# A change to a kernel

A Trainium2 kernel in raw Bass. Each change is traced through the code before it is run; then its result is given, and at the end why.

## The inputs

From the reference program:

~~~python
kernel_name = 'mk_gnn_resnorm_d2_gnn_r32_d7b6f4'
~~~

The reference program's inputs, by name, type and shape:

~~~text
x: float32 [3125, 64]
src: int32 [100000]
dst: int32 [100000]
edge_attr_16: float32 [100000, 16]
L0_gnn_W_att: float32 [64, 16]
L0_gnn_W_i: float32 [64, 64]
L0_gnn_b_i: float32 [64]
L0_gnn_W_j: float32 [64, 64]
L0_gnn_b_j: float32 [64]
L0_gnn_W_v: float32 [64, 64]
L0_gnn_b_v: float32 [64]
L0_gnn_res_dense_W: float32 [3, 64, 64]
L0_gnn_res_dense_b: float32 [3, 64]
L0_gnn_res_res_W: float32 [3, 64, 64]
L0_gnn_res_res_b: float32 [3, 64]
L0_gnn_gate: float32 [64]
L1_gnn_l1_wq: float32 [64, 128]
L1_gnn_l1_bq: float32 [128]
L1_gnn_l1_wk: float32 [64, 128]
L1_gnn_l1_bk: float32 [128]
L1_gnn_l1_wv: float32 [64, 128]
L1_gnn_l1_bv: float32 [128]
L1_gnn_l1_ws: float32 [64, 64]
L1_gnn_l1_bs: float32 [64]
L1_gnn_l2_wq: float32 [64, 128]
L1_gnn_l2_bq: float32 [128]
L1_gnn_l2_wk: float32 [64, 128]
L1_gnn_l2_bk: float32 [128]
L1_gnn_l2_wv: float32 [64, 128]
L1_gnn_l2_bv: float32 [128]
L1_gnn_l2_ws: float32 [64, 64]
L1_gnn_l2_bs: float32 [64]
~~~

## The kernel

This version passes the check below. Parts that the changes do not touch are left out, as marked.

~~~python
from contextlib import ExitStack
import concourse.bass as bass
from concourse import mybir
N = 3125
E = 100000
F = 64
R = 16
P = 125
NT = N // P
EJ = E // P
G = 8
NG = EJ // G
# ... lines 13 to 24 stand in the diff
HEADS = 2
EXP_LN_SET = 6
VW = F + 1
ATT = NC * NT
def build(nc, x, src, dst, edge_attr, W_att, W_i, b_i, W_j, b_j, W_v, b_v, rd_W, rd_b, rr_W, rr_b, gate,
# ... lines 30 to 33 left out
    ALU = mybir.AluOpType
    ACT = mybir.ActivationFunctionType
    AX = mybir.AxisListType.X
    layers = [(wq1, bq1, wk1, bk1, wv1, bv1, ws1, bs1), (wq2, bq2, wk2, bk2, wv2, bv2, ws2, bs2)]
# ... lines 38 to 44 stand in the diff
        def sb(name, cols, dt=f32):
            return ctx.enter_context(nc.sbuf_tensor(name, [128, cols], dt))
        sems = {}
        def sem(name):
# ... lines 49 to 55 stand in the diff
        SKt = sb("skip_nodes", NT * F)
        hTt = sb("h_features", ND)
# ... lines 58 to 64 stand in the diff
        qct = sb("q_chunk", D)
        WL = sb("layer_weights", 2 * (128 + 128 + 192))
        BC = sb("bias_columns", 12)
        ident = sb("identity", 128)
        identh = sb("identity16", 128, f16)
        small = sb("small", 192)
        halfc = sb("half_column", 1)
        kh = sb("keys16", 2 * G, f16)
        PS = ctx.enter_context(nc.psum_tensor("PS", [128, 8, 512], f32))
        def grid(t, a, off=0, b=None, parts=128):
            return t[0:parts, off:off + a * b].rearrange("p (a b) -> p a b", b=b)
        X = Xt[0:P, :].rearrange("p (j h f) -> p j h f", h=2, f=F)
        X1 = grid(X1t, NT, 0, F, P)
        H = grid(Ht, NT, 0, F, P)
        SK = grid(SKt, NT, 0, F, P)
        BD = grid(SKt, 9, 0, 128)
        BDraw = grid(T, 9, 0, 128)
        xT2 = O1t[:, 0:HC]
        M = kTt[:, 0:HC]
        Z = qTt[:, 0:HC]
        LG = Vt[:, 0:HC]
        XA = hTt[:, 0:HC]
# ... lines 87 to 93 stand in the diff
            return at[0] - n
        o = take(EJ)
        src_i = T[0:P, o:o + EJ].bitcast(i32)
        o = take(EJ)
        dst_i = T[0:P, o:o + EJ].bitcast(i32)
        SelS = grid(T, G, take(G * P), P, P)
        SelD = grid(T, G, take(G * P), P, P)
        SelP = grid(T, G, take(G * P), P, P)
        tmpP = grid(T, G, take(G * P), P, P)
        tmpS = grid(T, G, take(G * P), P, P)
        gx = [T[0:P, o:o + G * F] for o in (take(G * F), take(G * F))]
        msg = grid(T, G, take(G * F), F, P)
        cm = [T[0:P, o:o + G * F] for o in (take(G * F), take(G * F))]
        f8 = [T[0:P, o:o + G * R] for o in (take(G * R), take(G * R))]
        o = take(P)
        fT = T[:, o:o + P]
        o = take(G * F)
        Wblk = T[:, o:o + G * F]
        o = take(P)
        low = T[0:P, o:o + P]
        o = take(R)
# ... lines 115 to 125 stand in the diff
        sidx = [col(G).bitcast(i32) for _ in range(2)]
        cidx = [col(G).bitcast(i32) for _ in range(2)]
        cnt = [col(G) for _ in range(2)]
        trash_i = col(2).bitcast(i32)
        trash = col(2)
# ... lines 131 to 147 stand in the diff
        lnsum, lnvar = T[0:P, 9000:9000 + NT], T[0:P, 9100:9100 + NT]
        lnsq = grid(T, NT, 10000, F, P)
        def wq_(l):
            return WL[0:F + 1, l * 448:l * 448 + 128]
        def wk_(l):
            return WL[0:F + 1, l * 448 + 128:l * 448 + 256]
        def wv_(l):
            return WL[0:F + 1, l * 448 + 256:l * 448 + 448]
        pairs = [PS[:, 0:3, 0:500], PS[:, 3:4, 0:P]]
        block_at = [PS[:, j // 4, (j % 4) * P:(j % 4 + 1) * P] for j in range(HALF)]
        node_at = [PS[0:P, j // 4, (j % 4) * 128:(j % 4 + 1) * 128] for j in range(HALF)]
        lin5 = PS[:, 0:5, 0:LC]
        def five(v):
            return v.rearrange("p (a b) -> p a b", a=5)
# ... lines 162 to 168 stand in the diff
            for h in range(2):
                q = slice(64 * h, 64 * h + 64)
                for i, w in enumerate((W_i, W_j, W_v)):
                    sp.dma_start(BDraw[q, i, q], w).then_inc(sem("weights_loaded"), 16)
                for i, w in ((3, rd_W), (6, rr_W)):
                    sp.dma_start(BDraw[q, i:i + 3, q], w.rearrange("k g f -> g k f")).then_inc(sem("weights_loaded"), 16)
                for i, b in enumerate((b_i, b_j, b_v, gate)):
                    sp.dma_start(BC[q, i:i + 1], b.rearrange("(f o) -> f o", o=1)).then_inc(sem("weights_loaded"), 16)
                for i, b in ((4, rd_b), (7, rr_b)):
                    sp.dma_start(BC[q, i:i + 3], b.rearrange("k f -> f k")).then_inc(sem("weights_loaded"), 16)
            sp.dma_start(Watt, W_att).then_inc(sem("watt_loaded"), 16)
            sp.dma_start(src_i, src.rearrange("(p j) -> p j", p=P)).then_inc(sem("edges_loaded"), 16)
            sp.dma_start(dst_i, dst.rearrange("(p j) -> p j", p=P)).then_inc(sem("edges_loaded"), 16)
            for l, (wq, bq, wk, bk, wv, bv, ws, bs) in enumerate(layers):
                for w, b, dest in ((wq, bq, wq_(l)), (wk, bk, wk_(l)), (wv, bv, wv_(l)[:, 0:128]), (ws, bs, wv_(l)[:, 128:192])):
                    sp.dma_start(dest[0:F, :], w).then_inc(sem("layer_weights"), 16)
                    sp.dma_start(dest[F:F + 1, :], b.rearrange("(o f) -> o f", o=1)).then_inc(sem("layer_weights"), 16)
            sp.wait_ge(sem("fills_set"), 2)
            for u in range(ACCS):
                sp.dma_start(acc_dram[u].rearrange("(p t) f -> p (t f)", p=P), zero_tile).then_inc(sem("sums_cleared"), 16)
            for t in range(NT):
# ... lines 190 to 196 stand in the diff
                sp.dma_start(Wblk[R * j:R * j + R, F * j:F * j + F], WattT).then_inc(sem("wblk_ready"), 16)
            fe = edge_attr.rearrange("(p j) r -> p (j r)", p=P)
            def load_f(g, u, first):
                if not first:
                    sp.wait_ge(sem("fT_in_psum"), g - 1)
                sp.dma_start(f8[u], fe[:, bass.ds(g * (G * R), G * R)]).then_inc(sem(f"f_loaded{u}"), 16)
            for u in range(2):
                load_f(u, u, True)
            with sp.Fori(1, NG // 2) as k:
                for u in range(2):
# ... lines 207 to 228 stand in the diff
            nc.gpsimd.memset(BDraw, 0.0).then_inc(sem("bd_zeroed"), 1)
            nc.gpsimd.memset(ident[:, :], 0.0).then_inc(sem("ident_zeroed"), 1)
            pool.wait_ge(sem("ident_zeroed"), 1)
            nc.gpsimd.affine_select(out=ident[:, :], in_=ident[:, :], compare_op=ALU.not_equal, fill=1.0, base=0,
                                    pattern=[[-1, 128]], channel_multiplier=1).then_inc(sem("ident_ready"), 1)
            nc.gpsimd.memset(zero_tile, 0.0).then_inc(sem("fills_set"), 1)
            nc.gpsimd.memset(cfill, -0.5).then_inc(sem("fills_set"), 1)
# ... lines 236 to 240 left out
            nc.gpsimd.iota(trash_i[:, 0:1], pattern=[[0, 1]], base=N, channel_multiplier=1).then_inc(sem("trash_iota"), 1)
            nc.gpsimd.iota(trash_i[:, 1:2], pattern=[[0, 1]], base=N * ND, channel_multiplier=1).then_inc(sem("trash_iota"), 1)
            def settled():
                pool.sem_inc(sem("pool_waited"), 1)
# ... lines 245 to 259 left out
            def group(g, u, gathers, scatters):
# ... lines 261 to 265 left out
                settled()
# ... lines 267 to 271 left out
            pool.wait_ge(sem("xj_stored"), 16)
# ... lines 273 to 278 left out
            with pool.Fori(2, NG // 2) as k:
                for u in range(2):
                    group(2 * k + u, u, True, True)
# ... lines 282 to 296 stand in the diff
            def load_exp_ln():
                act.add_instruction(mybir.InstLoadActFuncSet(name=nc.get_next_instruction_name(), engine=mybir.EngineType.Activation, act_func_set_id=EXP_LN_SET, ins=[], outs=[]))
            load_exp_ln()
            def ssp(z):
# ... lines 301 to 305 left out
                nc.scalar.activation(LG, LG, ACT.Exp, scale=-1.0).then_inc(sem("ssp_exp"), 1)
                act.wait_ge(sem("ssp_exp"), k + 1)
                nc.scalar.activation(LG, LG, ACT.Ln, scale=0.5, bias=halfc[:, :]).then_inc(sem("ssp_ln"), 1)
# ... lines 309 to 315 left out
            nc.scalar.activation(xT2[:, 0:1500].rearrange("p (a b) -> p a b", a=3), pairs[0], ACT.Copy).then_inc(sem("xT_copied"), 1)
            nc.scalar.activation(xT2[:, 1500:HC].rearrange("p (a b) -> p a b", a=1), pairs[1], ACT.Copy).then_inc(sem("xT_copied"), 1)
# ... lines 318 to 321 left out
            nc.scalar.activation(BD[:, 0:8, :].rearrange("p (a b) c -> p a (b c)", a=2), PS[:, 4:6, :], ACT.Copy).then_inc(sem("bd_ready"), 1)
            nc.scalar.activation(BD[:, 8, :], PS[:, 6, 0:128], ACT.Copy).then_inc(sem("bd_ready"), 1)
            act.wait_ge(sem("watt_in_psum"), 1)
            nc.scalar.activation(WattT, PS[0:R, 7, 0:F], ACT.Copy).then_inc(sem("wattT_copied"), 1)
# ... lines 326 to 328 left out
            for h in range(2):
                nc.scalar.activation(XJn[:, HALF * h:HALF * h + 12, :].rearrange("p (a b) f -> p a b f", a=3),
                                     PS[0:P, 0:3, :].rearrange("p a (b h f) -> p a b h f", h=2, f=F)[:, :, :, h, :],
                                     ACT.Copy).then_inc(sem("xj_part"), 1)
                nc.scalar.activation(XJn[:, HALF * h + 12, :], PS[0:P, 3, F * h:F * h + F], ACT.Copy).then_inc(sem("xj_part"), 1)
            act.wait_ge(sem("xj_part"), 4)
            act.sem_inc(sem("xj_nodes"), 1)
            lin_bias(0)
            ssp(Z)
            def edge_group(g, u, first):
                act.wait_ge(sem("fT_in_psum"), g + 1)
                act.wait_ge(sem("g_in_psum"), g)
                nc.scalar.activation(fT, PS[:, 4, 0:P], ACT.Copy).then_inc(sem("fT_copied"), 1)
# ... lines 342 to 345 left out
                nc.scalar.activation(cm[u], PS[0:P, 6, :], ACT.Copy).then_inc(sem("combined"), 1)
# ... lines 347 to 359 left out
            for h in range(2):
                nc.scalar.activation(H[:, HALF * h:HALF * h + 12, :].rearrange("p (a b) f -> p a b f", a=3),
                                     PS[0:P, 0:3, :].rearrange("p a (b h f) -> p a b h f", h=2, f=F)[:, :, :, h, :],
                                     ACT.Copy).then_inc(sem("y_nodes"), 1)
            nc.scalar.activation(H[:, 12, :], PS[0:P, 3, 0:F], ACT.Copy).then_inc(sem("y_nodes"), 1)
            def ln_act(k):
                act.wait_ge(sem("ln_centered"), k + 1)
                nc.scalar.activation(lnsq, H, ACT.Square).then_inc(sem("ln_squared"), 1)
                act.wait_ge(sem("ln_var"), k + 1)
                nc.scalar.activation(lnvar, lnvar, ACT.Sqrt).then_inc(sem("ln_std"), 1)
# ... lines 370 to 430 stand in the diff
            ssp_n, lin_n = [0], [0]
            def ssp(z, dest):
                ssp_n[0] += 1
                dve.wait_ge(sem("ssp_ln"), ssp_n[0])
                nc.vector.scalar_tensor_tensor(dest, z, 0.0, LG, ALU.max, ALU.add).then_inc(sem("ssp_done"), 1)
            chain = [0]
            def link(ins):
                chain[0] += 1
                ins.then_inc(sem("vector_chain"), 1)
# ... lines 440 to 443 left out
            nc.vector.tensor_copy(identh[:, :], ident[:, :]).then_inc(sem("ident16_ready"), 1)
# ... lines 445 to 448 left out
            def stage(g, u):
                sl = bass.ds(g * G, G)
                nc.vector.tensor_copy(srcf, src_i[:, sl]).then_inc(sem("keys_copied"), 1)
                nc.vector.tensor_copy(dstf, dst_i[:, sl]).then_inc(sem("keys_copied"), 1)
                nc.vector.tensor_copy(dcur[u], dst_i[:, sl]).then_inc(sem("keys_copied"), 1)
                nc.vector.tensor_scalar(srch, src_i[:, sl], float(-(N // 2)), None, ALU.add).then_inc(sem("keys_copied"), 1)
                nc.vector.tensor_scalar(dsth, dst_i[:, sl], float(-(N // 2)), None, ALU.add).then_inc(sem("keys_copied"), 1)
                dve.wait_ge(sem("keys_copied"), 5 * g + 5)
                dve.sem_inc(sem("staged"), 1)
            def compute(g, u, k, first, last):
# ... lines 459 to 467 left out
                nc.vector.tensor_tensor(SelP, SelS, SelD, ALU.mult).then_inc(sem("pairs"), 1)
                lowb = low.unsqueeze(1).to_broadcast([P, G, P])
                nc.vector.tensor_tensor(tmpS, SelS, lowb, ALU.mult).then_inc(sem("before_s"), 1)
                dve.wait_ge(sem("pairs"), g + 1)
                nc.vector.tensor_tensor(tmpP, SelP, lowb, ALU.mult).then_inc(sem("before_p"), 1)
# ... lines 473 to 476 left out
                nc.vector.tensor_reduce(cnt[u], SelP, AX, ALU.add).then_inc(sem("counted"), 1)
                dve.wait_ge(sem("before_s"), g + 1)
                nc.vector.tensor_reduce(preS, tmpS, AX, ALU.add).then_inc(sem("earlier"), 1)
                dve.wait_ge(sem("before_p"), g + 1)
                nc.vector.tensor_reduce(preP, tmpP, AX, ALU.add).then_inc(sem("earlier"), 1)
                nc.vector.scalar_tensor_tensor(base, srcf, float(ND), dstf, ALU.mult, ALU.add).then_inc(sem("cells"), 1)
                nc.vector.tensor_scalar(tS, srcf, -1.0, trash[:, 0:1], ALU.mult, ALU.add).then_inc(sem("to_trash"), 1)
                dve.wait_ge(sem("cells"), g + 1)
                nc.vector.tensor_scalar(tC, base, -1.0, trash[:, 1:2], ALU.mult, ALU.add).then_inc(sem("to_trash"), 1)
                dve.wait_ge(sem("to_trash"), 2 * g + 2)
                dve.wait_ge(sem("earlier"), 2 * g + 2)
                nc.vector.scalar_tensor_tensor(tS, preS, 0.0, tS, ALU.is_gt, ALU.mult).then_inc(sem("moved"), 1)
                nc.vector.scalar_tensor_tensor(tC, preP, 0.0, tC, ALU.is_gt, ALU.mult).then_inc(sem("moved"), 1)
# ... lines 490 to 494 left out
                dve.sem_inc(sem("indexed"), 1)
# ... lines 496 to 499 left out
                nc.vector.tensor_tensor(msg.rearrange("p a b -> p (a b)"), gx[u], PS[0:P, 5, :], ALU.mult).then_inc(sem("messages"), 1)
# ... lines 501 to 514 left out
            for u in range(1, ACCS - 1):
                dve.wait_ge(sem(f"sums_loaded{u}"), 16)
                link(nc.vector.tensor_tensor(ACC[0], ACC[0], ACC[u], ALU.add))
            dve.wait_ge(sem(f"sums_loaded{ACCS - 1}"), 16)
            nc.vector.tensor_tensor(AGG[:, :, 0, :], ACC[0][:, 0:HALF, :], ACC[ACCS - 1][:, 0:HALF, :], ALU.add).then_inc(sem("pad_zeroed"), 1)
            nc.vector.tensor_tensor(AGG[:, 0:NT - HALF, 1, :], ACC[0][:, HALF:NT, :], ACC[ACCS - 1][:, HALF:NT, :], ALU.add).then_inc(sem("pad_zeroed"), 1)
            dve.wait_ge(sem("pad_zeroed"), 4)
            dve.sem_inc(sem("sums_ready"), 1)
            dve.wait_ge(sem("sum_blocks"), 1)
            nc.vector.tensor_tensor(M[:, 0:1500].rearrange("p (a b) -> p a b", a=3), M[:, 0:1500].rearrange("p (a b) -> p a b", a=3),
                                    pairs[0], ALU.add).then_inc(sem("m_part"), 1)
            nc.vector.tensor_tensor(M[:, 1500:HC], M[:, 1500:HC], PS[:, 3, 0:P], ALU.add).then_inc(sem("m_part"), 1)
            dve.wait_ge(sem("m_part"), 2)
            dve.sem_inc(sem("m_updated"), 1)
            lin_n[0] = 2
            for k in range(3):
# ... lines 531 to 533 left out
                nc.vector.scalar_tensor_tensor(five(M), lin5, BC[:, 7 + k:8 + k], five(M), ALU.add, ALU.add).then_inc(sem("res_added"), 1)
                dve.wait_ge(sem("res_added"), k + 1)
                dve.sem_inc(sem("lin_used"), 1)
                dve.sem_inc(sem("m_updated"), 1)
            ssp(M, XA)
            dve.wait_ge(sem("lin_used"), 9)
            link(nc.vector.scalar_tensor_tensor(Z, xT2, BC[:, 3:4], Z, ALU.mult, ALU.add))
            nc.vector.tensor_tensor(Z, Z, xT2, ALU.add).then_inc(sem("y_ready"), 1)
            def layernorm(k, dest):
                link(nc.vector.tensor_reduce(lnsum, H, AX, ALU.add))
                link(nc.vector.tensor_scalar(lnsum, lnsum, 1.0 / F, None, ALU.mult))
                nc.vector.tensor_tensor(H, H, lnsum.unsqueeze(2).to_broadcast([P, NT, F]), ALU.subtract).then_inc(sem("ln_centered"), 1)
                dve.wait_ge(sem("ln_squared"), k + 1)
                link(nc.vector.tensor_reduce(lnvar, lnsq, AX, ALU.add))
                nc.vector.tensor_scalar(lnvar, lnvar, 1.0 / F, 1e-5, ALU.mult, ALU.add).then_inc(sem("ln_var"), 1)
                dve.wait_ge(sem("ln_std"), k + 1)
                link(nc.vector.reciprocal(lnvar, lnvar))
                return nc.vector.tensor_tensor(dest, H, lnvar.unsqueeze(2).to_broadcast([P, NT, F]), ALU.mult)
# ... lines 552 to 559 stand in the diff
                    nc.vector.memset(V[:, :, h, F:F + 1], 1.0).then_inc(sem("ones_set"), 1)
                for b in range(13):
                    n = min(2, NT - 2 * b)
                    dve.wait_ge(sem("v_in_psum"), 13 * l + b + 1)
                    pv = PS[0:P, 2 + b % 4, 0:n * 192].rearrange("p (t c) -> p t c", t=n)
# ... lines 565 to 612 stand in the diff
                                             rec.rearrange("p t h -> p (t h)").unsqueeze(2).to_broadcast([P, NT * HEADS, F]), ALU.mult))
                link(nc.vector.tensor_tensor(H, att4[:, :, 0, :], att4[:, :, 1, :], ALU.add))
                ins = nc.vector.scalar_tensor_tensor(H, H, 0.5, SK, ALU.mult, ALU.add)
                if l == 0:
                    link(ins)
                    dve.sem_inc(sem("h_ready"), 1)
                else:
                    link(ins)
            link(nc.vector.tensor_tensor(H, H, X1, ALU.add))
            layernorm(1, H).then_inc(sem("result_ready"), 1)
        @block.tensor
        def _(pe):
            lin_n = [0]
            def lin(w, v):
                pe.wait_ge(sem("lin_used"), lin_n[0])
                lin_n[0] += 1
                for a in range(5):
                    ins = nc.tensor.matmul(PS[:, a, 0:LC], BD[:, w, :], v[:, a * LC:(a + 1) * LC], start=True, stop=True)
                ins.then_inc(sem("lin_done"), 1)
# ... lines 632 to 634 left out
            def to_features(a, name):
                for j in range(HALF):
                    ins = nc.tensor.transpose(block_at[j], a[:, j, :, :].rearrange("p h f -> p (h f)"), ident[0:P, 0:P])
                ins.then_inc(sem(name), 1)
            def to_nodes(a, name):
                for j in range(HALF):
                    ins = nc.tensor.transpose(node_at[j], a[:, j * P:(j + 1) * P], ident[:, :])
                ins.then_inc(sem(name), 1)
            to_features(X, "x_blocks")
            pe.wait_ge(sem("weights_loaded"), 16 * 22)
            for i in range(9):
                ins = nc.tensor.transpose(PS[:, 4 + i // 4, (i % 4) * 128:(i % 4 + 1) * 128], BDraw[:, i, :], ident[:, :])
            ins.then_inc(sem("bd_in_psum"), 1)
            pe.wait_ge(sem("watt_loaded"), 16)
            nc.tensor.transpose(PS[0:R, 7, 0:F], Watt, ident[0:F, 0:F]).then_inc(sem("watt_in_psum"), 1)
# ... lines 650 to 659 left out
            def edge_group(g, u, k):
                pe.wait_ge(sem("staged"), g + 1)
                pe.wait_ge(sem("matched"), 4 * g)
                for key, bank in ((srch, 0), (dsth, 2)):
                    for s in range(G):
                        ins = nc.tensor.matmul(PS[0:P, bank + s // 4, (s % 4) * P:(s % 4 + 1) * P],
                                               key[:, s:s + 1].to_broadcast([P, P]), identh[0:P, 0:P], start=True, stop=True)
                ins.then_inc(sem("keys_in_psum"), 1)
                pe.wait_ge(sem(f"f_loaded{u}"), 16 * (k + 1))
                pe.wait_ge(sem("fT_copied"), g)
                nc.tensor.transpose(PS[:, 4, 0:P], f8[u], ident[0:P, 0:P]).then_inc(sem("fT_in_psum"), 1)
# ... lines 671 to 676 left out
                for s in range(G):
                    ins = nc.tensor.matmul(PS[0:P, 6, s * F:(s + 1) * F], SelS[:, s, :], msg[:, s, :], start=True, stop=True)
                ins.then_inc(sem("comb_in_psum"), 1)
# ... lines 680 to 697 left out
            for l in range(2):
                Hin = X1 if l == 0 else H
                pe.wait_ge(sem("h_ready"), l + 1)
                for b in range(7):
                    n = min(4, NT - 4 * b)
                    for t in range(n):
# ... lines 704 to 783 stand in the diff
    import numpy as _np
    import concourse.bacc as _bacc
    from concourse import mybir as _mybir
# ... lines 787 to 789 left out
    for name in _INS:
        a = _np.ascontiguousarray(inputs[name])
        arrays[f"in_{name}_dram"] = a
        args.append(nc.dram_tensor(f"in_{name}_dram", a.shape, _mybir.dt.from_np(a.dtype), kind="ExternalInput").ap())
    for i, (shape, dtype) in enumerate(_OUTS):
        dt = _mybir.dt.from_np(_np.dtype(dtype))
        args.append(nc.dram_tensor(f"out_{i}_dram", shape, dt, kind="ExternalOutput").ap())
# ... lines 797 to 799 left out
~~~

## The check

Each version is built for the chip and then run in the instruction-level simulator with its race detector on. The run must end, and the outputs must be finite and agree with the reference within bounds. A version can fail by a data race, a semaphore race, a deadlock, NaN or inf, wrong values, a read of memory that it has not written, or a refusal by the build. The simulator fills memory that was never written with NaN and refuses most reads of bytes that still belong to an earlier tile.

## Change 1, to the kernel above

~~~diff
--- before.py
+++ after.py
@@ -13,12 +13,13 @@
 HALF = (NT + 1) // 2
 HC = HALF * P
 LC = HC // 5
-D = 450
-NC = -(-N // D)
+BLK = 2
+D = BLK * P
+NC = -(-NT // BLK)
 ND = NC * D
-DP = D // NT
-DB = D // 5
+QC = ND // 10
 RING = 5
+LAG = 4
 ACCS = G
 BIG = 1e30
 FLOOR = -1e20
@@ -38,7 +39,8 @@
     xj_dram = nc.dram_tensor("xj_rows", [N, F], f32, kind="Internal").ap()
     acc_dram = [nc.dram_tensor(f"message_sums{u}", [N + P, F], f32, kind="Internal").ap() for u in range(ACCS)]
     cnt_dram = nc.dram_tensor("edge_counts", [N * ND + P, 1], f32, kind="Internal").ap()
-    cnt_rows = cnt_dram[0:N * ND, :].rearrange("(p t d) o -> p t (d o)", p=P, t=NT)
+    cnt_rows = cnt_dram[0:N * ND, :].rearrange("(t p d) o -> p t (d o)", p=P, t=NT)
+    log_dram = nc.dram_tensor("log_counts", [NT, P, ND], f32, kind="Internal").ap()
     ctx = ExitStack()
     with ctx:
         ctx.enter_context(nc.allow_non_contiguous_dma(reason="short bias columns"))
@@ -49,7 +51,7 @@
             if name not in sems:
                 sems[name] = ctx.enter_context(nc.semaphore(name))
             return sems[name]
-        T = sb("scores", NT * HEADS * D)
+        T = sb("scores", 2 * NT * HEADS * D)
         Xt = sb("x_nodes", (NT + 1) * F)
         X1t = sb("x1_nodes", NT * F)
         Ht = sb("h_nodes", NT * F)
@@ -58,7 +60,7 @@
         qTt = sb("q_features", ND)
         kTt = sb("k_features", ND)
         Vt = sb("v_nodes", NT * HEADS * VW)
-        O1t = sb("attended1", ND)
+        O1t = sb("attended", NC * BLK * HEADS * VW)
         Rt = sb("running_max", HEADS * D)
         MBt = sb("max_of_targets", HEADS * D)
         CL = sb("counts_and_logs", 2 * RING * D)
@@ -87,7 +89,7 @@
         XJ = T[:, 1200:1200 + HC]
         XJn = grid(T, NT + 1, 3000, F, P)
         zero_tile = T[0:P, 5000:5000 + 26 * F]
-        cfill = CL[0:P, 0:ND]
+        cfill = T[0:P, 21000:21000 + ND]
         at = [7000]
         def take(n):
             at[0] += n
@@ -115,11 +117,11 @@
         Watt = T[0:F, o:o + R]
         o = take(F)
         WattT = T[0:R, o:o + F]
-        assert at[0] <= NT * HEADS * D
+        assert at[0] <= 21000
         sc = [0]
         def col(n, parts=P):
             sc[0] += n
-            assert sc[0] <= 192
+            assert sc[0] <= 160
             return small[0:parts, sc[0] - n:sc[0]]
         srcf, dstf, tS, tC, base, sumC, preS, preP = (col(G) for _ in range(8))
         dcur = [col(G).bitcast(i32) for _ in range(2)]
@@ -131,17 +133,17 @@
         srch, dsth = kh[0:P, 0:G], kh[0:P, G:2 * G]
         ACC = [grid(T, NT, u * NT * F, F, P) for u in range(ACCS)]
         AGG = X
-        Tt = T[0:P, :].rearrange("p (i h d) -> p i h d", i=NT, h=HEADS)
+        Tt = T[0:P, :].rearrange("p (b i h d) -> p b i h d", b=2, i=NT, h=HEADS)
         RM = Rt[0:P, :].rearrange("p (h d) -> p h d", h=HEADS)
         MB = MBt[0:P, :].rearrange("p (h d) -> p h d", h=HEADS)
         Cb = [CL[0:P, r * D:(r + 1) * D] for r in range(RING)]
         Lb = [CL[0:P, (RING + r) * D:(RING + r + 1) * D] for r in range(RING)]
         hT = hTt[0:F + 1, :]
-        qT, kT, qc = qTt[:, :], kTt[:, :].rearrange("c (t p) -> c t p", t=NT), qct[:, :]
+        qT, kT, qc = qTt[:, :], kTt[:, :], qct[:, :]
         V = Vt[0:P, :].rearrange("p (t h c) -> p t h c", t=NT, h=HEADS)
-        OT = [hTt[0:VW, :], O1t[0:VW, :]]
-        mrow = small[0:DB, 160:170]
-        NDn = T[0:P, 0:NT * HEADS * VW].rearrange("p (t h c) -> p t h c", t=NT, h=HEADS)
+        AO = O1t[0:P, :]
+        mrow = small[0:P, 160:160 + BLK * HEADS]
+        NDn = AO[:, 0:NT * HEADS * VW].rearrange("p (t h c) -> p t h c", t=NT, h=HEADS)
         rec = T[0:P, 4000:4000 + NT * HEADS].rearrange("p (t h) -> p t h", t=NT)
         att = grid(T, NT * HEADS, 5000, F, P)
         att4 = T[0:P, 5000:5000 + NT * HEADS * F].rearrange("p (t h c) -> p t h c", t=NT, h=HEADS)
@@ -162,7 +164,7 @@
         block = ctx.enter_context(nc.Block())
         @block.sync
         def _(sp):
-            xv = x.rearrange("(p t) f -> p t f", p=P)
+            xv = x.rearrange("(t p) f -> p t f", p=P)
             sp.dma_start(X[:, :, 0, :], xv[:, 0:HALF, :]).then_inc(sem("x_loaded"), 16)
             sp.dma_start(X[:, 0:NT - HALF, 1, :], xv[:, HALF:NT, :]).then_inc(sem("x_loaded"), 16)
             sp.wait_ge(sem("bd_zeroed"), 1)
@@ -190,7 +192,7 @@
                 sp.dma_start(cnt_rows[:, t, :], cfill).then_inc(sem("counts_cleared"), 16)
             sp.dma_start(cnt_dram[N * ND:N * ND + P, :], cfill[:, 0:1]).then_inc(sem("counts_cleared"), 16)
             sp.wait_ge(sem("xj_nodes"), 1)
-            sp.dma_start(xj_dram.rearrange("(p t) f -> p t f", p=P), XJn[:, 0:NT, :]).then_inc(sem("xj_stored"), 16)
+            sp.dma_start(xj_dram.rearrange("(t p) f -> p t f", p=P), XJn[:, 0:NT, :]).then_inc(sem("xj_stored"), 16)
             sp.wait_ge(sem("wblk_zeroed"), 1)
             sp.wait_ge(sem("wattT_copied"), 1)
             for j in range(G):
@@ -207,22 +209,41 @@
                     load_f(2 * k + u, u, False)
             for u in range(ACCS):
                 sp.wait_ge(sem(f"sum_added{u}"), 16 * NG)
-                sp.dma_start(ACC[u], acc_dram[u][0:N, :].rearrange("(p t) f -> p t f", p=P)).then_inc(sem(f"sums_loaded{u}"), 16)
+                sp.dma_start(ACC[u], acc_dram[u][0:N, :].rearrange("(t p) f -> p t f", p=P)).then_inc(sem(f"sums_loaded{u}"), 16)
             sp.wait_ge(sem("count_added"), 16 * EJ)
             for l in range(2):
-                def load_c(c, i, first):
+                if l:
+                    for r in range(RING):
+                        sp.wait_ge(sem(f"log_stored{r}"), 16 * ATT // RING)
+                def settled():
+                    sp.sem_inc(sem("sync_waited"), 1)
+                def load(c, i):
                     n = l * ATT + c * NT + i
                     r = i % RING
-                    if not first:
-                        sp.wait_ge(sem("log_ready"), n - RING + 1)
-                    sp.dma_start(Cb[r], cnt_rows[:, i, bass.ds(c * D, D)]).then_inc(sem(f"count_loaded{r}"), 16)
-                for i in range(NT):
-                    load_c(0, i, l == 0 and i < RING)
+                    if not (isinstance(n, int) and n < RING):
+                        sp.wait_ge(sem("scored"), n - RING + 1)
+                        settled()
+                        if l == 0:
+                            sp.wait_ge(sem(f"log_stored{r}"), 16 * (NT // RING) * c + 16 * (i // RING))
+                        settled()
+                    src_rows = log_dram.rearrange("t p d -> p t d") if l else cnt_rows
+                    sp.dma_start(Cb[r], src_rows[:, i, bass.ds(c * D, D)]).then_inc(sem(f"count_loaded{r}"), 16)
+                def store(c, i):
+                    n = l * ATT + c * NT + i
+                    sp.wait_ge(sem("masked"), n + 1)
+                    settled()
+                    sp.dma_start(log_dram[i, :, bass.ds(c * D, D)], Cb[i % RING]).then_inc(sem(f"log_stored{i % RING}"), 16)
+                def chunk(c):
+                    for i in range(NT + 3):
+                        if i < NT:
+                            load(c, i)
+                        if l == 0 and i >= 3:
+                            store(c, i - 3)
+                chunk(0)
                 with sp.Fori(1, NC) as c:
-                    for i in range(NT):
-                        load_c(c, i, False)
+                    chunk(c)
             sp.wait_ge(sem("result_ready"), 1)
-            sp.dma_start(out.rearrange("(p t) f -> p t f", p=P), H).then_inc(sem("stored"), 16)
+            sp.dma_start(out.rearrange("(t p) f -> p t f", p=P), H).then_inc(sem("stored"), 16)
             sp.wait_ge(sem("stored"), 16)
         @block.gpsimd
         def _(pool):
@@ -282,15 +303,16 @@
             for u in range(2):
                 group(NG + u, u, False, True)
             for l in range(2):
-                def shift(c, i):
+                def shift(c, b, i):
                     if i == 0:
                         pool.wait_ge(sem("max_spread"), l * NC + c + 1)
-                    nc.gpsimd.tensor_tensor(Tt[:, i], Tt[:, i], MB, ALU.subtract).then_inc(sem("shifted"), 1)
-                with pool.Fori(1, NC) as c:
-                    for i in range(NT):
-                        shift(c - 1, i)
+                    nc.gpsimd.tensor_tensor(Tt[:, b, i], Tt[:, b, i], MB, ALU.subtract).then_inc(sem("shifted"), 1)
+                with pool.Fori(0, NC // 2) as k:
+                    for b in range(2):
+                        for i in range(NT):
+                            shift(2 * k + b, b, i)
                 for i in range(NT):
-                    shift(NC - 1, i)
+                    shift(NC - 1, 0, i)
         @block.scalar
         def _(act):
             ssp_n, lin_n = [0], [0]
@@ -370,61 +392,58 @@
             ln_act(0)
             load_exp_ln()
             for l in range(2):
-                hv = hT[0:F, 0:N].rearrange("c (p t) -> c t p", t=NT)
                 act.wait_ge(sem("hT_cleared"), l + 1)
                 for b in range(7):
                     n = min(4, NT - 4 * b)
                     act.wait_ge(sem("h_block"), 7 * l + b + 1)
-                    nc.scalar.activation(hv[:, 4 * b:4 * b + n, :],
-                                         PS[0:F, b, 0:n * P].rearrange("c (t p) -> c t p", t=n), ACT.Copy
+                    nc.scalar.activation(hT[0:F, 4 * b * P:(4 * b + n) * P], PS[0:F, b, 0:n * P], ACT.Copy
                                          ).then_inc(sem("hT_copied"), 1)
-                for c in range(NC):
-                    act.wait_ge(sem("qk_in_psum"), 2 * NC * l + 2 * c + 1)
-                    nc.scalar.activation(qT[:, c * D:(c + 1) * D], PS[:, 0, 0:D], ACT.Copy, scale=0.125).then_inc(sem("qk_copied"), 1)
-                    act.wait_ge(sem("qk_in_psum"), 2 * NC * l + 2 * c + 2)
-                    nc.scalar.activation(kT[:, :, c * DP:(c + 1) * DP], PS[:, 1, 0:D].rearrange("c (p t) -> c t p", t=NT), ACT.Copy
-                                         ).then_inc(sem("qk_copied"), 1)
+                for c in range(10):
+                    act.wait_ge(sem("qk_in_psum"), 20 * l + 2 * c + 1)
+                    nc.scalar.activation(qT[:, c * QC:(c + 1) * QC], PS[:, 0, 0:QC], ACT.Copy, scale=0.125).then_inc(sem("qk_copied"), 1)
+                    act.wait_ge(sem("qk_in_psum"), 20 * l + 2 * c + 2)
+                    nc.scalar.activation(kT[:, c * QC:(c + 1) * QC], PS[:, 1, 0:QC], ACT.Copy).then_inc(sem("qk_copied"), 1)
                 def logs(c, i):
-                    n = l * ATT + c * NT + i
-                    act.wait_ge(sem(f"count_loaded{i % RING}"), 16 * (NT // RING) * c + 16 * (l * ATT // RING + i // RING + 1))
+                    n = c * NT + i
+                    act.wait_ge(sem(f"count_loaded{i % RING}"), 16 * (NT // RING) * c + 16 * (i // RING + 1))
                     if not (isinstance(n, int) and n < RING):
-                        act.wait_ge(sem("log_ready"), n - RING + 1)
+                        act.wait_ge(sem("masked"), n - RING + 1)
                     nc.scalar.activation(Lb[i % RING], Cb[i % RING], ACT.Abs).then_inc(sem("magnitude"), 1)
                     act.wait_ge(sem("magnitude"), n + 1)
                     nc.scalar.activation(Lb[i % RING], Lb[i % RING], ACT.Ln, bias=halfc[0:P, :]).then_inc(sem("logged"), 1)
-                def exps(c, i):
+                def exps(c, b, i):
                     n = l * ATT + c * NT + i
                     act.wait_ge(sem("shifted"), n + 1)
-                    nc.scalar.activation(Tt[:, i], Tt[:, i], ACT.Exp).then_inc(sem("weighed"), 1)
-                def stage(c, first, last):
+                    nc.scalar.activation(Tt[:, b, i], Tt[:, b, i], ACT.Exp).then_inc(sem("weighed"), 1)
+                def stage(c, b, first, last):
                     if not last:
-                        act.wait_ge(sem("scores_in_psum"), l * ATT + c * NT)
+                        if not (isinstance(c, int) and l == 0 and c == 0):
+                            act.wait_ge(sem("scores_in_psum"), l * ATT + c * NT)
                         if isinstance(c, int) and c == 0:
-                            act.wait_ge(sem("qk_copied"), 2 * NC * (l + 1))
+                            act.wait_ge(sem("qk_copied"), 20 * (l + 1))
                         nc.scalar.activation(qc, qT[:, bass.ds(c * D, D)], ACT.Copy).then_inc(sem("qc_ready"), 1)
+                    if not last and l == 0:
+                        for i in range(LAG):
+                            logs(c, i)
+                    if not first:
+                        act.wait_ge(sem("max_in_psum"), l * NC + c)
+                        nc.scalar.activation(MB, PS[0:P, 7, 0:HEADS * D].rearrange("p (h d) -> p h d", h=HEADS), ACT.Copy).then_inc(sem("max_spread"), 1)
                     for i in range(NT):
-                        if not last:
-                            logs(c, i)
                         if not first:
-                            exps(c - 1, i)
-                    if not last:
-                        act.wait_ge(sem("max_in_psum"), l * NC + c + 1)
-                        act.wait_ge(sem("shifted"), l * ATT + c * NT)
-                        nc.scalar.activation(MB, PS[0:P, 6:8, 0:D], ACT.Copy).then_inc(sem("max_spread"), 1)
+                            exps(c - 1, 1 - b, i)
+                        if not last and l == 0 and i + LAG < NT:
+                            logs(c, i + LAG)
                     if not first:
                         act.wait_ge(sem("weighted_sums"), l * ATT + c * NT)
-                        for h in range(HEADS):
-                            nc.scalar.activation(OT[h][:, bass.ds((c - 1) * D, D)], PS[0:VW, 4 + h, 0:D], ACT.Copy
-                                                 ).then_inc(sem("attended"), 1)
-                stage(0, True, False)
-                with act.Fori(1, NC) as c:
-                    stage(c, False, False)
-                stage(NC, False, True)
-                for b in range(9):
-                    n = min(3, NT - 3 * b)
-                    act.wait_ge(sem("att_block"), 9 * l + b + 1)
-                    nc.scalar.activation(NDn[:, 3 * b:3 * b + n].rearrange("p t h c -> p (t h c)"), PS[0:P, b % 8, 0:n * HEADS * VW], ACT.Copy
-                                         ).then_inc(sem("att_copied"), 1)
+                        nc.scalar.activation(AO[:, bass.ds((c - 1) * (BLK * HEADS * VW), BLK * HEADS * VW)],
+                                             PS[0:P, 6 - b, 0:BLK * HEADS * VW], ACT.Copy).then_inc(sem("attended"), 1)
+                if l == 0:
+                    act.sem_inc(sem("attended"), 2)
+                stage(0, 0, True, False)
+                with act.Fori(0, NC // 2) as k:
+                    stage(2 * k + 1, 1, False, False)
+                    stage(2 * k + 2, 0, False, False)
+                stage(NC, 1, False, True)
             ln_act(1)
         @block.vector
         def _(dve):
@@ -552,8 +571,6 @@
             dve.wait_ge(sem("y_nodes"), 3)
             layernorm(0, X1).then_inc(sem("h_ready"), 1)
             for l in range(2):
-                if l:
-                    dve.wait_ge(sem("att_block"), 9 * l)
                 link(nc.vector.memset(hTt[0:F + 1, :], 0.0))
                 nc.vector.memset(hTt[F:F + 1, :], 1.0).then_inc(sem("hT_cleared"), 1)
                 for h in range(HEADS):
@@ -565,48 +582,48 @@
                     for h in range(HEADS):
                         nc.vector.tensor_copy(V[:, 2 * b:2 * b + n, h, 0:F], pv[:, :, F * h:F * h + F]).then_inc(sem("v_copied"), 1)
                     nc.vector.tensor_copy(SK[:, 2 * b:2 * b + n, :], pv[:, :, 128:192]).then_inc(sem("v_copied"), 1)
-                def running(c, i):
+                def log_mask(c, i):
+                    dve.wait_ge(sem("logged"), c * NT + i + 1)
+                    nc.vector.scalar_tensor_tensor(Cb[i % RING], Cb[i % RING], BIG, Lb[i % RING], ALU.mult, ALU.min
+                                                   ).then_inc(sem("masked"), 1)
+                def score(c, b, i):
                     n = l * ATT + c * NT + i
+                    if l == 0:
+                        dve.wait_ge(sem("masked"), n + 1)
+                    else:
+                        dve.wait_ge(sem(f"count_loaded{i % RING}"), 16 * (NT // RING) * c + 16 * (l * ATT // RING + i // RING + 1))
+                    dve.wait_ge(sem("scores_in_psum"), n + 1)
+                    nc.vector.tensor_tensor(Tt[:, b, i], PS[0:P, i % RING, 0:HEADS * D].rearrange("p (h d) -> p h d", h=HEADS),
+                                            Cb[i % RING].unsqueeze(1).to_broadcast([P, HEADS, D]), ALU.add).then_inc(sem("scored"), 1)
+                def running(c, b, i):
+                    n = l * ATT + c * NT + i
+                    dve.wait_ge(sem("scored"), n + 1)
                     if i == 0:
-                        dve.wait_ge(sem("max_moved"), l * NC + c)
-                        nc.vector.tensor_copy(RM, Tt[:, 0]).then_inc(sem("max_run"), 1)
+                        nc.vector.tensor_copy(RM, Tt[:, b, 0]).then_inc(sem("max_run"), 1)
                     else:
                         dve.wait_ge(sem("max_run"), n)
-                        nc.vector.tensor_tensor(RM, RM, Tt[:, i], ALU.max).then_inc(sem("max_run"), 1)
-                def log_mask(c, i):
-                    n = l * ATT + c * NT + i
-                    dve.wait_ge(sem("logged"), n + 1)
-                    nc.vector.scalar_tensor_tensor(Lb[i % RING], Cb[i % RING], BIG, Lb[i % RING], ALU.mult, ALU.min
-                                                   ).then_inc(sem("masked"), 1)
-                def score(c, i):
-                    n = l * ATT + c * NT + i
-                    dve.wait_ge(sem("masked"), n + 1)
-                    dve.wait_ge(sem("scores_in_psum"), n + 1)
-                    if not (isinstance(c, int) and c == 0):
-                        dve.wait_ge(sem("weighted_sums"), n - NT + 1)
-                    s = 2 * (i % 2)
-                    nc.vector.tensor_tensor(Tt[:, i], PS[0:P, s:s + 2, 0:D], Lb[i % RING].unsqueeze(1).to_broadcast([P, HEADS, D]),
-                                            ALU.add).then_inc(sem("scored"), 1)
-                    dve.wait_ge(sem("scored"), n + 1)
-                    dve.sem_inc(sem("log_ready"), 1)
-                def stage_att(c):
+                        nc.vector.tensor_tensor(RM, RM, Tt[:, b, i], ALU.max).then_inc(sem("max_run"), 1)
+                def column_max(c):
+                    dve.wait_ge(sem("max_moved"), l * NC + c + 1)
+                    nc.vector.tensor_reduce(mrow, PS[0:P, 7, 0:HEADS * D].rearrange("p (a b) -> p a b", b=P), AX, ALU.max
+                                            ).then_inc(sem("max_reduced"), 1)
+                    dve.wait_ge(sem("max_reduced"), l * NC + c + 1)
+                    nc.vector.tensor_scalar(mrow, mrow, FLOOR, None, ALU.max).then_inc(sem("max_ready"), 1)
+                def stage_att(c, b, first):
                     for i in range(NT + 2):
-                        if i < NT:
+                        if i < NT and l == 0:
                             log_mask(c, i)
                         if i >= 2:
-                            score(c, i - 2)
-                            running(c, i - 2)
-                    dve.wait_ge(sem("max_moved"), l * NC + c + 1)
-                    for b in range(3):
-                        n = min(4, 10 - 4 * b)
-                        nc.vector.tensor_reduce(mrow[:, 4 * b:4 * b + n], PS[0:DB, b, 0:n * P].rearrange("p (a b) -> p a b", a=n), AX, ALU.max
-                                                ).then_inc(sem("max_reduced"), 1)
-                    dve.wait_ge(sem("max_reduced"), 3 * (l * NC + c) + 3)
-                    nc.vector.tensor_scalar(mrow, mrow, FLOOR, None, ALU.max).then_inc(sem("max_ready"), 1)
-                stage_att(0)
-                with dve.Fori(1, NC) as c:
-                    stage_att(c)
-                dve.wait_ge(sem("att_copied"), 9 * (l + 1))
+                            score(c, b, i - 2)
+                            if i == 2 and not first:
+                                column_max(c - 1)
+                            running(c, b, i - 2)
+                stage_att(0, 0, True)
+                with dve.Fori(0, NC // 2) as k:
+                    stage_att(2 * k + 1, 1, False)
+                    stage_att(2 * k + 2, 0, False)
+                column_max(NC - 1)
+                dve.wait_ge(sem("attended"), 2 + NC * (l + 1))
                 link(nc.vector.tensor_scalar(rec, NDn[:, :, :, F], 1e-16, None, ALU.add))
                 link(nc.vector.reciprocal(rec, rec))
                 link(nc.vector.tensor_tensor(att, NDn.rearrange("p t h c -> p (t h) c")[:, :, 0:F],
@@ -704,80 +721,75 @@
                         ins = nc.tensor.transpose(PS[0:F, b, t * P:(t + 1) * P], Hin[:, 4 * b + t, :], ident[0:P, 0:P])
                     ins.then_inc(sem("h_block"), 1)
                 pe.wait_ge(sem("hT_copied"), 7 * (l + 1))
-                hv = hT[:, 0:N].rearrange("c (p t) -> c t p", t=NT)
                 def qk(c, w, bank, n):
                     pe.wait_ge(sem("qk_copied"), max(n - 1, 0))
-                    nc.tensor.matmul(PS[:, bank, 0:D], w, hT[:, c * D:(c + 1) * D], start=True, stop=True).then_inc(sem("qk_in_psum"), 1)
+                    nc.tensor.matmul(PS[:, bank, 0:QC], w, hT[:, c * QC:(c + 1) * QC], start=True, stop=True).then_inc(sem("qk_in_psum"), 1)
                 def values(b):
                     n = min(2, NT - 2 * b)
                     v = 13 * l + b
                     pe.wait_ge(sem("v_copied"), 3 * max(v - 3, 0))
                     for t in range(n):
-                        ins = nc.tensor.matmul(PS[0:P, 2 + b % 4, t * 192:(t + 1) * 192], hv[:, 2 * b + t, :], wv_(l), start=True, stop=True)
+                        ins = nc.tensor.matmul(PS[0:P, 2 + b % 4, t * 192:(t + 1) * 192], hT[:, (2 * b + t) * P:(2 * b + t + 1) * P], wv_(l), start=True, stop=True)
                     ins.then_inc(sem("v_in_psum"), 1)
-                for c in range(NC):
-                    qk(c, wq_(l), 0, 2 * NC * l + 2 * c)
-                    qk(c, wk_(l), 1, 2 * NC * l + 2 * c + 1)
+                for c in range(10):
+                    qk(c, wq_(l), 0, 20 * l + 2 * c)
+                    qk(c, wk_(l), 1, 20 * l + 2 * c + 1)
                     values(c)
-                for b in range(NC, 13):
+                for b in range(10, 13):
                     values(b)
-                pe.wait_ge(sem("qk_copied"), 2 * NC * (l + 1))
+                pe.wait_ge(sem("qk_copied"), 20 * (l + 1))
                 pe.wait_ge(sem("v_copied"), 39 * (l + 1))
                 pe.wait_ge(sem("ones_set"), 2 * (l + 1))
                 def scores(c, i):
                     n = l * ATT + c * NT + i
-                    pe.wait_ge(sem("scored"), n if i == 0 else n - 1)
+                    if not (isinstance(n, int) and n < RING):
+                        pe.wait_ge(sem("scored"), n - RING + 1)
                     for h in range(HEADS):
-                        ins = nc.tensor.matmul(PS[0:P, 2 * (i % 2) + h, 0:D], kT[64 * h:64 * h + 64, i, 0:P], qc[64 * h:64 * h + 64, :],
-                                               start=True, stop=True)
+                        ins = nc.tensor.matmul(PS[0:P, i % RING, h * D:(h + 1) * D], kT[64 * h:64 * h + 64, i * P:(i + 1) * P],
+                                               qc[64 * h:64 * h + 64, :], start=True, stop=True)
                     ins.then_inc(sem("scores_in_psum"), 1)
-                def weighted(c, i):
+                def weighted(c, b, i):
                     n = l * ATT + c * NT + i
                     pe.wait_ge(sem("weighed"), n + 1)
                     if i == 0:
-                        pe.wait_ge(sem("attended"), 2 * (l * NC + c))
-                    for h in range(HEADS):
-                        ins = nc.tensor.matmul(PS[0:VW, 4 + h, 0:D], V[:, i, h, :], Tt[:, i, h, :], start=i == 0, stop=i == NT - 1)
+                        pe.wait_ge(sem("attended"), l * NC + c + 1)
+                    for a in range(BLK):
+                        for h in range(HEADS):
+                            o = (HEADS * a + h) * VW
+                            ins = nc.tensor.matmul(PS[0:P, 5 + b, o:o + VW], Tt[:, b, i, h, a * P:(a + 1) * P], V[:, i, h, :],
+                                                   start=i == 0 and a == 0 and h == 0, stop=i == NT - 1, skip_group_check=True)
                     ins.then_inc(sem("weighted_sums"), 1)
-                def stage_att(c, first, last):
+                def move_max(c):
+                    pe.wait_ge(sem("max_run"), l * ATT + (c + 1) * NT)
+                    for q in range(BLK * HEADS):
+                        ins = nc.tensor.transpose(PS[0:P, 7, q * P:(q + 1) * P], Rt[0:P, q * P:(q + 1) * P], ident[0:P, 0:P])
+                    ins.then_inc(sem("max_moved"), 1)
+                def spread_max(c):
+                    pe.wait_ge(sem("max_ready"), l * NC + c + 1)
+                    for q in range(BLK * HEADS):
+                        ins = nc.tensor.matmul(PS[0:P, 7, q * P:(q + 1) * P], mrow[:, q:q + 1].to_broadcast([P, P]),
+                                               ident[0:P, 0:P], start=True, stop=True)
+                    ins.then_inc(sem("max_in_psum"), 1)
+                def stage_att(c, b, first, last):
                     if not last:
                         pe.wait_ge(sem("qc_ready"), l * NC + c + 1)
-                        if not (isinstance(c, int) and l == 0 and c == 0):
-                            pe.wait_ge(sem("max_reduced"), 3 * (l * NC + c))
-                    for i in range(NT + 1):
-                        if i >= 1 and not first:
-                            weighted(c - 1, i - 1)
-                        if i < NT and not last:
+                    for i in range(LAG):
+                        if not last:
                             scores(c, i)
-                    if last:
-                        return
-                    pe.wait_ge(sem("scored"), l * ATT + (c + 1) * NT)
-                    pe.wait_ge(sem("max_run"), l * ATT + (c + 1) * NT)
-                    for b in range(10):
-                        ins = nc.tensor.transpose(PS[0:DB, b // 4, (b % 4) * P:(b % 4 + 1) * P],
-                                                  RM[:, b // 5, (b % 5) * DB:(b % 5 + 1) * DB], ident[0:P, 0:P])
-                    ins.then_inc(sem("max_moved"), 1)
-                    pe.wait_ge(sem("max_ready"), l * NC + c + 1)
-                    pe.wait_ge(sem("max_spread"), l * NC + c)
-                    for b in range(10):
-                        ins = nc.tensor.matmul(PS[0:P, 6 + b // 5, (b % 5) * DB:(b % 5 + 1) * DB], mrow[:, b:b + 1].to_broadcast([DB, P]),
-                                               ident[0:DB, 0:DB], start=True, stop=True)
-                    ins.then_inc(sem("max_in_psum"), 1)
-                stage_att(0, True, False)
-                with pe.Fori(1, NC) as c:
-                    stage_att(c, False, False)
-                stage_att(NC, False, True)
-                pe.wait_ge(sem("attended"), 2 * NC * (l + 1))
-                ov = [OT[h][:, 0:N].rearrange("c (p t) -> c t p", t=NT) for h in range(HEADS)]
-                for b in range(9):
-                    n = min(3, NT - 3 * b)
-                    if b == 8:
-                        pe.wait_ge(sem("att_copied"), 9 * l + 1)
-                    for t in range(n):
-                        for h in range(HEADS):
-                            ins = nc.tensor.transpose(PS[0:P, b % 8, (2 * t + h) * VW:(2 * t + h + 1) * VW], ov[h][:, 3 * b + t, :],
-                                                      ident[0:VW, 0:VW])
-                    ins.then_inc(sem("att_block"), 1)
+                        if not first and i == 0:
+                            move_max(c - 1)
+                        if not first and i == LAG - 1:
+                            spread_max(c - 1)
+                    for i in range(NT):
+                        if not last and i + LAG < NT:
+                            scores(c, i + LAG)
+                        if not first:
+                            weighted(c - 1, 1 - b, i)
+                stage_att(0, 0, True, False)
+                with pe.Fori(0, NC // 2) as k:
+                    stage_att(2 * k + 1, 1, False, False)
+                    stage_att(2 * k + 2, 0, False, False)
+                stage_att(NC, 1, False, True)
 _INS = ['x', 'src', 'dst', 'edge_attr_16', 'L0_gnn_W_att', 'L0_gnn_W_i', 'L0_gnn_b_i', 'L0_gnn_W_j', 'L0_gnn_b_j', 'L0_gnn_W_v', 'L0_gnn_b_v', 'L0_gnn_res_dense_W', 'L0_gnn_res_dense_b', 'L0_gnn_res_res_W', 'L0_gnn_res_res_b', 'L0_gnn_gate', 'L1_gnn_l1_wq', 'L1_gnn_l1_bq', 'L1_gnn_l1_wk', 'L1_gnn_l1_bk', 'L1_gnn_l1_wv', 'L1_gnn_l1_bv', 'L1_gnn_l1_ws', 'L1_gnn_l1_bs', 'L1_gnn_l2_wq', 'L1_gnn_l2_bq', 'L1_gnn_l2_wk', 'L1_gnn_l2_bk', 'L1_gnn_l2_wv', 'L1_gnn_l2_bv', 'L1_gnn_l2_ws', 'L1_gnn_l2_bs']
 _OUTS = [((3125, 64), 'float32')]
 def kernel(**inputs):
~~~

### Trace

1. The diff, in order.
- Constants: BLK=2, D=250, NC=13, ND=3250, QC=325, LAG=4, hence ATT=325.
- DRAM: `cnt_rows` becomes t-major, `log_dram` [25,125,3250] is new.
- SBUF: T doubles its score buffers (25000 columns), O1t becomes 3380 columns, `cfill` moves to T[21000:24250], limits become 21000 and 160.
- Views: `Tt` gains b, `AO`, `mrow` [125,4], `NDn` on AO.
- SP: x, xj, sums and out become `(t p)`; count load plus log store on the Cb ring.
- Pool: `shift` takes a buffer.
- ACT: hT, q and k copies, logs only in layer 0, MB from bank 7, `attended` from banks 5/6 with a head start of 2.
- DVE: mask in place in Cb, new `score`, `running`, `column_max`.
- PE: scores in banks 0-4, weighted sums in 5/6 with T as stationary, maxima in 7; output transposes are gone.

2. Space. Does T fit? Bytes per partition: T 100000; Xt 6656; X1, H, SK 19200; hT, q, k 39000; V 13000; O1 13520; R and MB 4000; CL 10000; qc 1000; WL 3584; BC 48; identities 768; small 768; halfc and kh 36. The sum is 211580, against about 208 KiB. It fits by about 1,200 bytes, and the growth over the old layout is only 120.

3. Overlays. The takes run 7000 +1600 +5000 +1024 +512 +1024 +256 +125 +512 +125 +16 +64 = 17258, under 21000, so `cfill` is apart from them. ACC ends at 12800. The columns in `small` sum to about 132, below 160, and mrow is 160:164. Closed.

4. Node order. Node t*125+p is used by x, xj, sums, count rows and out. `acc_dram` clearing keeps (p t) over 3250 rows, which only writes zero. The count cell is src*3250+dst, at most about 10.16M, under 2^24, so the fp32 index is exact. A destination in chunk c is (2c+a)*125+p, and `o = (HEADS * a + h) * VW` with chunk stride 260 gives `NDn` block t=2c+a. Consistent. Padding at t=25 is masked and never read by NDn.

5. q/k/v. `qk` with 325 columns covers 3250 in ten trips. Matmul n waits `qk_copied` >= n-1, which covers n-2 on the same bank. V runs b=0..9 then 10..12. The zeroed hT supplies the padding. In layer 1 the hT memset loses its `att_block` wait, but hT is no longer OT[0], and DVE has passed `attended` >= 15, after every layer-0 q/k matmul. Closed.

6. Loops. ACT, DVE and PE run stage 0, then k=0..5 gives 1..12, with ACT and PE adding 13. Pool runs c=0..11, then 12 with b=0. Parity agrees with `1 - b`.

7. Cb ring, layer 0. Load n waits `scored` >= n-4 and `log_stored{r}` >= 80c+16(i//5). At c=0, i=5 this is scored 1 and stored 16; store(0) was issued at SP trip 3. At c=1, i=0 it is stored 80, five stores on slot 0, the last at trip 23. Scored n-5 implies masked and logged, so ACT's Abs has finished reading. Each slot has one load and one store semaphore, with no second transfer of one kind in flight.

8. Layer 1 ring. SP first waits 16*325//5 = 1040 on each of five stores, so every row of `log_dram` is written. DVE waits 80c+16*(65+i//5+1), the exact count. Lb is guarded by `masked` >= n-4 in layer 0 and unused later. In-place `ALU.mult, ALU.min` gives min(C*1e30, ln), -5e29 for an absent edge. Values agree.

9. Tt reuse. DVE writes Tt[b] for chunk c where PE read chunk c-2; the old `weighted_sums` wait is gone. Can it overtake? ACT stage c-1 ends with `weighted_sums` >= (c-1)*NT, covering c-2; then stage c raises `qc_ready`, PE computes scores(c,i), and DVE waits `scores_in_psum` >= n+1. Closed through semaphores.

10. Maxima. RM is overwritten by running(c,0), which follows `column_max(c - 1)` and its `max_moved` wait. Bank 7: move_max(c-1) follows qc_ready(c), which in ACT's FIFO follows the MB copy of c-2; in the last stage PE has already consumed `weighed` of c-2. spread_max waits `max_ready`, after the reduce. Mapping: flat column h*250+a*125+n = q*125+n with q=2h+a, matching transpose, reduce and spread. MB is overwritten at stage c after exps(c-2,24) waited `shifted`. Closed.

11. Accumulation. Banks 5/6 hold four 65-column groups, 260 columns. Only the first matmul has start=True. By the Trainium skill's PSUM page, the clear covers the bank over the written quadrants, all four here with 125 partitions, and the other groups overwrite on clear bits. Columns are disjoint, so sums are right. `attended`: the head start of 2 makes chunk c wait for copies >= 13l+c-1, the same bank's previous user. At l=1, c=0 parity repeats bank 5, but `h_ready` already needed 15. DVE's final waits are 15 and 28, equal to 2+13 and 2+26.

12. Deadlock. ACT stage c issues logs 0..3 before waiting `max_in_psum`. DVE column_max(c-1) at trip 2 needs logs 0..2, and score(c,0). PE issues scores 0..3 before spread_max, scores(c,3) needing only scored(c-1,23). Middle: scores(c,i+4) needs scored(c,i-1), which needs mask(c,i+1), which needs logs(c,i+1), earlier than exps(c-1,i). SP's store(c,i-3) needs only mask(c,i-3). At the last trip, logs(c,24) is issued at i=20. No cycle.

13. Scores. `PS[0:P, i % RING, h * D:(h + 1) * D]` puts both heads, 500 columns, in one bank. The h=1 start clears only bits, and h=0 is finished, so the data survive. The operands are `kT[64 * h:64 * h + 64, ...]`, row halves 0 and 64, formerly in separate banks. The skill's PSUM page warns that different row tiles writing one bank x quadrant can collide. No semaphore separates the two matmuls. Issue and completion are in program order by the skill's TensorE page, but starts may be a few ns apart, so this is a real chip hazard. Whether the race detector counts two writes of one engine's queue is not shown by any printed line; their bytes are disjoint. It stays open as the main risk.

14. Weighing. Steps 2 to 12 close with exact counts, space and mapping. The riskiest new access otherwise is DVE's write to Tt, closed by `dve.wait_ge(sem("scores_in_psum"), n + 1)`. The row-tile pair in step 13 is the one possible fault, a bank conflict, and would come first if modelled. Values are right in program order, so a pass is the likelier outcome.

Verdict before the run: it passes the check (chance of passing: 68 in 100).

### Result

The version failed with a data race.

~~~text
PsumBankConflict: PSUM bank conflict (core 0): PE WRITE(PS) and the earlier PE WRITE(PS) both use PSUM bank 0, partitions 0-31, and nothing orders them: the earlier instruction is PE instruction #2778 and engine PE is only synchronized with PE instructions through #2777. PSUM collision: two Tensor Engine matmuls from different row tiles (stationary operands at SBUF partitions 0 and 64, tiling mode 64x128) write the same PSUM bank quadrant (partitions 0-124 and 0-124) without ordering. The PE array runs different row tiles of one tiling mode concurrently; on trn2 this is NRT error 1004 (PSUM_COLLISION) at 4 or more fp32 columns per matmul and silently wrong sums at 1-2 columns.
Prior Instruction I-5712 :  PE Matmult wait:S[qc_ready]>=1 out=[dt.float32@PS_set:[[4096, 125], [1, 250]]] in=[dt.float32@q_chunk_set:[[250, 64], [1, 250]], dt.float32@k_features_set:[[3250, 64], [1, 125]]] start_tensor_calc=True stop_tensor_calc=True tile_size=(64, 128) tile_position=(0, 0) 
Current Instruction I-5713 :  PE Matmult out=[dt.float32@PS_set+250:[[4096, 125], [1, 250]]] in=[dt.float32@q_chunk_set+16000:[[250, 64], [1, 250]], dt.float32@k_features_set+208000:[[3250, 64], [1, 125]]] start_tensor_calc=True stop_tensor_calc=True tile_size=(64, 128) tile_position=(64, 0)  update:S[scores_in_psum]++1
~~~

## Trying a fix

Step 13 found this fault. I-5712 and I-5713 are the h=0 and h=1 matmuls of `scores`, with stationary operands at partitions 0 and 64, both writing bank 0. PE is synchronized only through #2777, so h=1 must wait for #2778's completion. Separate head banks would break the ring of five.

~~~diff
--- before.py
+++ after.py
@@ -746,6 +746,10 @@
                         pe.wait_ge(sem("scored"), n - RING + 1)
                     for h in range(HEADS):
+                        if h:
+                            pe.wait_ge(sem("head_scored"), n + 1)
                         ins = nc.tensor.matmul(PS[0:P, i % RING, h * D:(h + 1) * D], kT[64 * h:64 * h + 64, i * P:(i + 1) * P],
                                                qc[64 * h:64 * h + 64, :], start=True, stop=True)
+                        if h == 0:
+                            ins.then_inc(sem("head_scored"), 1)
                     ins.then_inc(sem("scores_in_psum"), 1)
                 def weighted(c, b, i):
~~~

Each `scores` call adds one to `head_scored` when its h=0 matmul completes, and the wait for n + 1 covers exactly that matmul in both layers, so h=1 starts after it. The h=0 matmul depends on nothing later, so no cycle arises. One more semaphore and more computed wait values are small build risks. `weighted`, `move_max` and `spread_max` use full row tiles. A fault later in the attention loops could still be hidden. Chance of passing: 83 in 100.

The patched version passed the check.

The run confirms that ordering the two head matmuls clears the conflict, and that no second fault failed the check; nothing was run on a chip. The wait on `head_scored` cures the fault and gives up the overlap of the two row tiles. A bank for each head, as before the change, would also serve, with fewer than five score slots.

## Why change 1 failed

The rule that decides the case stands in the message and on the Trainium skill's PSUM page: TensorE writes from different row tiles into one bank and quadrant collide when they run at the same time, even in disjoint columns. At 250 columns per matmul, above the stated 4, that is error 1004, so the fault is real on a chip too. Before the change, `PS[0:P, 2 * (i % 2) + h, 0:D]` gave each head a bank of its own.

The trace in hindsight. Step 13 reached the exact pair and cited the PSUM page's warning, then left it as "It stays open as the main risk", and step 14 forecast a pass because "Values are right in program order". The open question was whether the race detector counts two writes of one engine's queue whose bytes are disjoint; the message answers that it does for two matmuls of one tiling mode from different row tiles that write one bank quadrant. This agrees with the page: the guard goes by bank and quadrant, not by address, and its rule for row tiles is about two writes of the same engine.

Step 13 is also false in "h=0 is finished". Completion in program order does not mean that h=0 ends before h=1 starts; the TensorE page gives start gaps of about 4 ns for different tiles. In the patched version the wait on `head_scored` makes that sentence true, and the later clear of the bits then does no harm. The sums in steps 2 and 3 recount correctly, and the passing run shows no second fault.

To carry over. When a change packs matmul outputs into one PSUM bank, compare the start partitions of their operands: if two matmuls of one tiling mode that nothing orders sit in different row tiles (here 0 and 64) and write the same quadrant of that bank, they need operands at one start partition, separate banks or quadrants, or a wait for the first one's completion or an explicit drain between them, even when the columns are disjoint.
